# Fifteen features on the counted path: batch schedule, refills and tail loops rewritten for a gathered batch count independent of M

A Trainium2 kernel in raw Bass, reviewed for correctness before it was run.

## The reference

~~~python
import numpy as np
import jax
import jax.numpy as jnp
def _softmax(x, axis=-1):
    return jax.nn.softmax(x, axis=axis)
def _gelu(x):
    return jax.nn.gelu(x, approximate=True)
def _silu(x):
    return jax.nn.silu(x)
def _sigmoid(x):
    return jax.nn.sigmoid(x)
def _layernorm(x, axis=-1, eps=1e-05):
    m = jnp.mean(x, axis=axis, keepdims=True)
    v = jnp.var(x, axis=axis, keepdims=True)
    return (x - m) / jnp.sqrt(v + eps)
def _scatter_add(tgt, idx, src, axis=0):
    return tgt.at[idx].add(src)
def _segment_sum(src, seg, n):
    return jax.ops.segment_sum(src, seg, n)
kernel_name = 'mk_rec_standalone_d1_rec_r8_12985b'
def setup_inputs(seed: int=0):
    np.random.seed(seed)
    _w = jnp.asarray
    def _rec_inputs():
        import jax
        import jax.numpy as jnp
        _rk = jax.random.key(seed)
        r_ids = jax.random.randint(jax.random.fold_in(_rk, 1), (512, 32, 20), 0, 12500, jnp.int32)
        r_lengths = jax.random.randint(jax.random.fold_in(_rk, 2), (512, 32), 0, 21, jnp.int32)
        return (r_ids, r_lengths)
    r_ids, r_lengths = _rec_inputs()
    def _L0_rec_setup():
        import jax, jax.numpy as jnp
        import numpy as np
        B, F, V, L, E = (512, 32, 12500, 20, 64)
        key = jax.random.key(seed)
        k1, k2, k3 = jax.random.split(key, 3)
        ids = jax.random.randint(k1, (B, F, L), 0, V, dtype=jnp.int64)
        lengths = jax.random.randint(k2, (B, F), 0, L + 1, dtype=jnp.int64)
        tables = jax.random.normal(k3, (F, V, E), dtype=jnp.float32) * 0.02
        return {'ids': ids, 'lengths': lengths, 'tables': tables}
    _L0_rec_all = _L0_rec_setup()
    _L0_rec_in = {k: v for k, v in _L0_rec_all.items() if k in ('tables',)}
    del _L0_rec_all
    return {'r_ids': r_ids, 'r_lengths': r_lengths, 'L0_rec_tables': _L0_rec_in['tables']}
def reference(r_ids, r_lengths, L0_rec_tables):
    import jax
    import jax.numpy as jnp
    def _L0_rec_ref(ids, lengths, tables):
        import jax, jax.numpy as jnp
        import numpy as np
        B, F, V, L, E = (512, 32, 12500, 20, 64)
        F_, V_, E_ = tables.shape
        Bq, _, L_ = ids.shape
        flat = tables.reshape(F_ * V_, E_)
        offs = jnp.arange(F_, dtype=ids.dtype)[None, :, None] * V_
        emb = flat[ids + offs]
        mask = (jnp.arange(L_) < lengths[..., None]).astype(emb.dtype)
        pooled = jnp.einsum('bfle,bfl->bfe', emb, mask)
        out = pooled.reshape(Bq, F_ * E_)
        return jnp.nan_to_num(out)
    y = _L0_rec_ref(r_ids, r_lengths, L0_rec_tables)
    return y
_drawn_inputs = setup_inputs
def setup_inputs(seed=0):
    import zlib
    import numpy as np
    out = dict(_drawn_inputs(seed))
    spreads = {}
    factors = {}
    for name, (base, spread) in spreads.items():
        noise = np.random.default_rng([zlib.crc32(name.encode()), seed]).standard_normal(out[name].shape)
        drawn = base * np.exp(spread * noise) if base else spread * noise
        out[name] = jnp.asarray(drawn.astype(out[name].dtype))
    for name, factor in factors.items():
        out[name] = (out[name] * factor).astype(out[name].dtype)
    return out
~~~

## The kernel before

This version passed the check below.

~~~python
from contextlib import ExitStack
import concourse.bass as bass
from concourse import mybir
P = 128
M = 14
TRIO = 3
GROUP = 2 * TRIO
SETS = 3
PARTS = 3
CHUNKS = 7
PER_CHUNK = 6
LAG = 3
SLOW = 2
BUFFERS = 4
FIFTH = (0, 2, 1, 3, 4)
UP = (True, True, False, False, True)
BUFFER = (0, 1, 0, 2, 3)
SLOTS = len(BUFFER)
NEXT = ((2, 0), (1, 1), (0, 1), (3, 1), (4, 1))
SKIP = 1 << 22
DMA_SCRATCH = 15 * 1024
FMAX = 3.4028234663852886e38
MAGIC = 12582912.0
ALU = mybir.AluOpType
ACT = mybir.ActivationFunctionType
F32 = mybir.dt.float32
F16 = mybir.dt.float16
BF16 = mybir.dt.bfloat16
I32 = mybir.dt.int32
U8 = mybir.dt.uint8
AX_X = mybir.AxisListType.X
def geometry(B, V):
    J = -(-V // P)
    HALF = B // 2
    return J, HALF, 1 + CHUNKS * PER_CHUNK
def build_embedding_bag(nc, ids, lengths, tables, lookup_ids, lookup_lengths, lookup_place, ramps, triangle,
                        out_counted, out_gathered):
    B, F, L = ids.shape
    _, V, E = tables.shape
    J, HALF, GROUPS = geometry(B, V)
    G = F - M
    BLOCKS = B // P
    TILES = BLOCKS * G
    RANKS = TILES * P
    RECORD = L + 1
    WIDE = J * TRIO
    JC = J // CHUNKS
    CE = JC * E
    PADDED = GROUPS * GROUP
    N = M * 2 * GROUPS
    EXTRA = TILES - M * SLOTS
    TAKES = [M + (1 if k < EXTRA else 0) for k in range(SLOTS)]
    by_fifth = sorted(range(SLOTS), key=lambda k: FIFTH[k])
    FIRST = [sum(TAKES[m] for m in by_fifth[:FIFTH[k]]) for k in range(SLOTS)]
    COLUMN = [sum(TAKES[:k]) for k in range(SLOTS)]
    assert 0 <= EXTRA <= SLOTS and all(UP[:EXTRA]) and J % CHUNKS == 0 and PADDED >= HALF
    assert TRIO * L <= 64 and WIDE <= 512 and HALF == 2 * P and 2 * PARTS * E <= 512
    assert (M - 1) * V + J * P <= F * V and F * V + SKIP < 1 << 24
    table_rows = tables.rearrange("f v e -> (f v) e")
    sorted_records = nc.dram_tensor("sorted_records", (RANKS, RECORD), I32, kind="Internal").ap()
    counted_rows = out_counted.rearrange("(m p) n -> p m n", p=P)
    with ExitStack() as ctx:
        def sb(name, shape, dt):
            return ctx.enter_context(nc.sbuf_tensor(name, shape, dt))
        def psum(name, shape, dt):
            return ctx.enter_context(nc.psum_tensor(name, shape, dt))
        def sem(name):
            return ctx.enter_context(nc.semaphore(name))
        counts = [sb(f"counts{h}", [P, J, PADDED], BF16) for h in range(2)]
        table = sb("table", [P, PARTS, J * E], F32)
        onehot_p = sb("onehot_p", [P, PER_CHUNK // 2 + 1, P, 2], BF16)
        onehot_j = sb("onehot_j", [P, PER_CHUNK + 1, WIDE], BF16)
        ramp = sb("ramp", [P, 2 * P + WIDE], F16)
        place = sb("place", [P, 2], F32)
        p_of = sb("p_of", [P, N], U8)
        p_now = sb("p_now", [P, 2, GROUPS], F16)
        j_of = sb("j_of", [P, N], F16)
        pooled = sb("pooled", [P, BLOCKS * E], F32)
        row_now = sb("row_now", [P, BUFFERS, RECORD], I32)
        rows = sb("rows", [P, BUFFERS, L * E], F32)
        summed = sb("summed", [P, SLOTS * E], F32)
        place_summed = sb("place_summed", [P, SLOTS], I32)
        gathered = sb("gathered", [P, SLOTS * E], F32)
        place_now = sb("place_now", [P, SLOTS], I32)
        depth = sb("depth", [P, TILES], I32)
        arrival = sb("arrival", [P, TILES], I32)
        zero = sb("zero", [P, 1], F32)
        is_nan = sb("is_nan", [P, max(BLOCKS, SLOTS) * E], U8)
        rank = summed[:].bitcast(I32)[:, 0:TILES]
        scratch = counts[1][:].rearrange("p a b -> p (a b)").bitcast(I32)
        at = [0]
        def piece(n, dt=I32):
            at[0] += n
            v = scratch[:, at[0] - n:at[0]]
            return v if dt == I32 else v.bitcast(dt)
        look_id, look_len = piece(N), piece(N)
        work_a, work_b = piece(N, F32), piece(N, F32)
        id_tile = piece(TILES * L).rearrange("p (k n) -> p k n", k=BLOCKS)
        len_tile = piece(TILES)
        first_row = piece(G * L).rearrange("p (f l) -> p f l", l=L)
        position = piece(G * L).rearrange("p (f l) -> p f l", l=L)
        masked = piece(G * L).rearrange("p (f l) -> p f l", l=L)
        value = piece(L + 1)
        last_rank = piece(TILES)
        length = piece(TILES, F32)
        has = piece((L + 1) * TILES, F32)
        until = piece((L + 1) * TILES, F32)
        before = piece(L + 1, F32)
        shift = piece(L + 1, F32)
        below = piece(L + 1, F32)
        rank_f, depth_f, arrival_f = piece(TILES, F32), piece(TILES, F32), piece(TILES, F32)
        halves = piece(P + L + 1).bitcast(F16)
        tri, has_sum, before_h = halves[:, 0:2 * P], halves[:, 2 * P:2 * P + L + 1], halves[:, 2 * P + L + 1:2 * (P + L + 1)]
        record_words = rows[:].rearrange("p s n -> p (s n)").bitcast(I32)[:, (BUFFERS * L * E - TILES * RECORD):]
        records = record_words.rearrange("p (t w) -> p t w", w=RECORD)
        pairs = [psum(f"pairs{s}", [P, 2, 512], F32) for s in range(SETS)]
        sums = [psum(f"sums{h}", [P, 512], F32) for h in range(2)]
        ramps_in = sem("ramps_in")
        lookups_in = sem("lookups_in")
        gather_ids_in = sem("gather_ids_in")
        iotas_done = sem("iotas_done")
        prepared = sem("prepared")
        table_in = [sem(f"table_in{c}") for c in range(CHUNKS)]
        table_landed = sem("table_landed")
        rest_done = sem("rest_done")
        parts_ready = sem("parts_ready")
        table_used = sem("table_used")
        onehots_ready = sem("onehots_ready")
        counted = sem("counted")
        counts_saved = sem("counts_saved")
        sums_done = sem("sums_done")
        sums_read = sem("sums_read")
        p_now_ready = sem("p_now_ready")
        clean_step = sem("clean_step")
        waited = sem("waited")
        pooled_ready = sem("pooled_ready")
        pooled_stored = sem("pooled_stored")
        pooled_free = sem("pooled_free")
        lengths_in = sem("lengths_in")
        length_counts = sem("length_counts")
        ranked = sem("ranked")
        records_ready = sem("records_ready")
        records_out = sem("records_out")
        records_gone = sem("records_gone")
        first_rows_in = sem("first_rows_in")
        depths_ready = sem("depths_ready")
        buffer_zeroed = [sem(f"buffer_zeroed{s}") for s in range(SLOTS)]
        row_now_in = [sem(f"row_now_in{s}") for s in range(SLOTS)]
        gathered_free = sem("gathered_free")
        fill_begun = sem("fill_begun")
        rows_in = [sem(f"rows_in{s}") for s in range(SLOTS)]
        added = sem("added")
        gathered_ready = sem("gathered_ready")
        gathered_stored = sem("gathered_stored")
        def group(f, h, c, i):
            return f * (2 * GROUPS) + c * PER_CHUNK + (h * GROUPS + i + 1)
        def buffer_p(i):
            return (0, 0) if i < 0 else (1 + i // 2, i % 2)
        def pair(h, i):
            return pairs[(h + i + 1) % SETS]
        def tile(b, k):
            return FIRST[k] + b if UP[k] else FIRST[k] + TAKES[k] - 1 - b
        def first_in_buffer(k):
            return BUFFER.index(BUFFER[k]) == k
        def known(n, below):
            return isinstance(n, int) and n < below
        block = ctx.enter_context(nc.Block())
        @block.sync
        def _(sp):
            sp.dma_start(look_id, lookup_ids).then_inc(lookups_in, 16)
            sp.dma_start(look_len, lookup_lengths).then_inc(lookups_in, 16)
            sp.dma_start(ramp[:], ramps).then_inc(ramps_in, 16)
            sp.dma_start(place[:], lookup_place).then_inc(ramps_in, 16)
            sp.sem_inc(pooled_free, 1)
            def load(f, c):
                src = table_rows[bass.ds(f * V, J * P), :].rearrange("(p j) e -> p (j e)", j=J)
                sp.dma_start(table[:, 0, c * CE:(c + 1) * CE], src[:, c * CE:(c + 1) * CE]).then_inc(table_in[c], 16)
            def report(f, c):
                sp.wait_ge(table_in[c], f * 16 + 16)
                sp.sem_inc(table_landed, 1)
            def store(f):
                sp.wait_ge(pooled_ready, f + 1)
                sp.dma_start(counted_rows[:, :, bass.ds(f * E, E)],
                             pooled[:].rearrange("p (m e) -> p m e", e=E)).then_inc(pooled_stored, 16)
                sp.wait_ge(pooled_stored, f * 16 + 16)
                sp.sem_inc(pooled_free, 1)
            for c in range(CHUNKS):
                load(0, c)
            for c in range(CHUNKS):
                report(0, c)
            with sp.Fori(1, M) as f:
                for c in range(CHUNKS):
                    if c < CHUNKS - 1:
                        sp.wait_ge(table_used, (f - 1) * (CHUNKS - 1) + (c + 1))
                    else:
                        sp.wait_ge(sums_done, 2 * f)
                    load(f, c)
                    if c:
                        report(f, c - 1)
                report(f, CHUNKS - 1)
                store(f - 1)
            store(M - 1)
        @block.gpsimd
        def _(pool):
            for out, pattern, base, by in (
                (value, [[1, L + 1]], 0, 0),
                (first_row, [[V, G], [0, L]], M * V, 0),
                (position, [[0, G], [1, L]], 0, 0),
                (records[:, :, L], [[P, TILES]], 0, 1),
            ) + tuple(
                (last_rank[:, COLUMN[k]:COLUMN[k] + TAKES[k]], [[P if UP[k] else -P, TAKES[k]]], tile(0, k) * P + P - 1, 0)
                for k in range(SLOTS)
            ):
                nc.gpsimd.iota(out, pattern=pattern, base=base, channel_multiplier=by).then_inc(iotas_done, 1)
            last_row = pool.to_reg(F * V - 1)
            pool.sem_inc(gathered_free, 1)
            pool.wait_ge(records_ready, 1)
            for t in range(TILES):
                nc.gpsimd.indirect_dma_start(
                    out=sorted_records, out_offset=bass.IndirectOffsetOnAxis(ap=rank[:, t:t + 1], axis=0),
                    in_=records[:, t, :], in_offset=None).then_inc(records_out, 16)
            pool.wait_ge(records_out, 16 * TILES)
            for k in range(SLOTS):
                if first_in_buffer(k):
                    nc.gpsimd.dma_start(row_now[:, BUFFER[k], :],
                                        sorted_records[tile(0, k) * P:(tile(0, k) + 1) * P, :]).then_inc(first_rows_in, 16)
            nc.gpsimd.memset(record_words, 0).then_inc(records_gone, 1)
            pool.wait_ge(records_gone, 1)
            pool.wait_ge(depths_ready, 1)
            pool.wait_ge(first_rows_in, 16 * BUFFERS)
            def gather(b, k):
                pool.wait_ge(buffer_zeroed[k], b + 1)
                refills = b if first_in_buffer(k) else b + 1
                if not known(refills, 1):
                    pool.wait_ge(row_now_in[k], refills * 16)
                pool.sem_inc(fill_begun, 1)
                n = pool.value_load(depth[0:1, bass.ds(b + COLUMN[k], 1)], min_val=1, max_val=L)
                with ExitStack() as deeper:
                    for l in range(L):
                        if l:
                            deeper.enter_context(pool.If(n > l))
                        nc.gpsimd.indirect_dma_start(
                            out=rows[:, BUFFER[k], l * E:(l + 1) * E], out_offset=None, in_=table_rows,
                            in_offset=bass.IndirectOffsetOnAxis(ap=row_now[:, BUFFER[k], l:l + 1], axis=0),
                            bounds_check=last_row, oob_is_err=False).then_inc(rows_in[k], 16)
            def put(b, slots):
                pool.wait_ge(gathered_ready, b + 1)
                pool.sem_inc(fill_begun, 1)
                for k in range(slots):
                    nc.gpsimd.indirect_dma_start(
                        out=out_gathered, out_offset=bass.IndirectOffsetOnAxis(ap=place_now[:, k:k + 1], axis=0),
                        in_=gathered[:, k * E:(k + 1) * E], in_offset=None).then_inc(gathered_stored, 16)
            def free_gathered(b):
                pool.wait_ge(gathered_stored, (b + 1) * (16 * SLOTS))
                pool.sem_inc(gathered_free, 1)
            for k in range(SLOTS):
                gather(0, k)
            with pool.Fori(1, M) as b:
                gather(b, 0)
                gather(b, 1)
                put(b - 1, SLOTS)
                gather(b, 2)
                gather(b, 3)
                free_gathered(b - 1)
                gather(b, 4)
            put(M - 1, SLOTS)
            for k in range(EXTRA):
                gather(M, k)
            free_gathered(M - 1)
            put(M, EXTRA)
            pool.wait_ge(gathered_stored, 16 * TILES)
        @block.scalar
        def _(act):
            act.dma_start(len_tile.rearrange("p (k f) -> p k f", k=BLOCKS),
                          lengths[:, M:F].rearrange("(k p) f -> p k f", p=P)).then_inc(lengths_in, 16)
            act.dma_start(tri, triangle).then_inc(lengths_in, 16)
            act.dma_start(id_tile, ids[:, M:F, :].rearrange("(k p) f l -> p k (f l)", p=P)).then_inc(gather_ids_in, 16)
            def save_counts(f, h, c, i):
                g = PER_CHUNK * c + (i + 1)
                act.wait_ge(counted, group(f, h, c, i) + 1)
                dst = counts[h][:, :, bass.ds(g * GROUP, GROUP)].rearrange("p j (t b) -> p t j b", t=2)
                src = pair(h, i)[:, :, 0:WIDE].rearrange("p t (j b) -> p t j b", b=TRIO)
                nc.scalar.activation(dst, src, ACT.Copy).then_inc(counts_saved, 1)
            def refill(b, k):
                act.wait_ge(added, b * SLOTS + (k + 1))
                n, later = NEXT[k]
                act.dma_start(row_now[:, BUFFER[k], :],
                              sorted_records[bass.ds(tile(b + later, n) * P, P), :]).then_inc(row_now_in[n], 16)
                nc.scalar.activation(rows[:, BUFFER[k], :], zero[:].to_broadcast([P, L * E]),
                                     ACT.Copy).then_inc(buffer_zeroed[n], 1)
            def feature(f, first):
                for h in range(2):
                    save_counts(f, h, 0, -1)
                    turns = {0: ((0, 2), (2, CHUNKS)), 1: ((0, 1), (1, CHUNKS - SLOW + 1), (CHUNKS - SLOW + 1, CHUNKS))}[h]
                    slots = {0: ((0,), ()), 1: ((1,), (2,), (3, 4))}[h]
                    for (lo, hi), ks in zip(turns, slots):
                        with act.Fori(lo, hi) as c:
                            for i in range(PER_CHUNK):
                                save_counts(f, h, c, i)
                        if not first:
                            for k in ks:
                                refill(f - 1, k)
            feature(0, True)
            with act.Fori(1, M) as f:
                feature(f, False)
            for k in range(SLOTS):
                if NEXT[k][1] == 0 or NEXT[k][0] < EXTRA:
                    refill(M - 1, k)
        @block.tensor
        def _(pe):
            def count(f, h, c, i):
                n = group(f, h, c, i)
                pe.wait_ge(onehots_ready, n + 1)
                free = n - (SETS - 2 if h == 0 and c == 0 and i < 1 else SETS - 1)
                if not known(free, 1):
                    pe.wait_ge(counts_saved, free)
                k, x = buffer_p(i)
                for t in range(2):
                    last = nc.tensor.matmul(pair(h, i)[:, t, 0:WIDE], onehot_p[64 * t:64 * t + 64, k, :, x],
                                            onehot_j[64 * t:64 * t + 64, i + 1, :], start=True, stop=True)
                last.then_inc(counted, 1)
            parts = table[:].bitcast(BF16).rearrange("p t (j e x) -> p t j e x", e=E, x=2)
            def multiply(h, j0, j1):
                for j in range(j0, j1):
                    for k in range(HALF // P):
                        last = nc.tensor.matmul(sums[h][:, k * PARTS * E:(k + 1) * PARTS * E],
                                                counts[h][:, j, k * P:(k + 1) * P], parts[:, :, j, :, 1],
                                                start=(j == 0 and k == 0), stop=(j == J - 1), skip_group_check=True)
                if j1 == J:
                    last.then_inc(sums_done, 1)
                elif h == 1 and j1 % JC == 0:
                    last.then_inc(table_used, 1)
            def phase(f, h, with_counts=True, with_products=True):
                if with_counts:
                    count(f, h, 0, -1)
                if with_products:
                    pe.wait_ge(counts_saved, group(f, h, 0, -1))
                    free = 2 * f + (h - 1)
                    if not known(free, 1):
                        pe.wait_ge(sums_read, free)
                for c in range(CHUNKS):
                    for i in range(PER_CHUNK):
                        if with_counts:
                            count(f, h, c, i)
                        if with_products:
                            if h == 1 and i == 0:
                                pe.wait_ge(parts_ready, f * CHUNKS + (c + 1))
                            multiply(1 - h, c * JC + i * JC // PER_CHUNK, c * JC + (i + 1) * JC // PER_CHUNK)
            pe.wait_ge(length_counts, 1)
            at_rank = pairs[0][:, 0, 0:L + 1]
            nc.tensor.matmul(at_rank, tri[:, 0:P], has_sum, start=True, stop=False)
            nc.tensor.matmul(at_rank, tri[:, P:2 * P], before_h, start=False, stop=True)
            nc.tensor.matmul(pairs[0][:, 1, 0:L + 1], tri[:, P:2 * P], before_h, start=True, stop=True).then_inc(ranked, 1)
            phase(0, 0, with_products=False)
            phase(0, 1)
            with pe.Fori(1, M) as f:
                for h in range(2):
                    phase(f, h)
            phase(M, 0, with_counts=False)
        @block.vector
        def _(dve):
            done = [0]
            def step(ins):
                done[0] += 1
                ins.then_inc(prepared, 1)
                dve.wait_ge(prepared, done[0])
            def rows_of_block(k):
                idx = records[:, k * G:(k + 1) * G, 0:L]
                lens = len_tile[:, k * G:(k + 1) * G].unsqueeze(2).to_broadcast([P, G, L])
                nc.vector.tensor_tensor(masked, position, lens, ALU.is_ge)
                step(nc.vector.tensor_tensor(idx, id_tile[:, k, :].rearrange("p (f l) -> p f l", l=L), first_row, ALU.add))
                step(nc.vector.scalar_tensor_tensor(out=idx, in0=masked, scalar=float(SKIP), in1=idx,
                                                    op0=ALU.mult, op1=ALU.add))
            def by_value(x):
                return x.rearrange("p (v t) -> p v t", t=TILES)
            def over_tiles(x):
                return x.unsqueeze(2).to_broadcast([P, L + 1, TILES])
            def count_lengths():
                step(nc.vector.tensor_scalar(length, len_tile, 0.0, float(L), ALU.max, ALU.min))
                step(nc.vector.tensor_tensor(by_value(has), length.unsqueeze(1).to_broadcast([P, L + 1, TILES]),
                                             over_tiles(value), ALU.is_equal))
                step(nc.vector.tensor_tensor_scan(until, has, has, 0.0, ALU.add, ALU.max))
                ends = by_value(until)[:, :, TILES - 1]
                nc.vector.memset(before[:, 0:1], 0.0)
                step(nc.vector.tensor_copy(before[:, 1:L + 1], ends[:, 0:L]))
                nc.vector.tensor_copy(before_h, before)
                nc.vector.tensor_tensor(has_sum, ends, before, ALU.subtract).then_inc(length_counts, 1)
            def rank_bags():
                dve.wait_ge(ranked, 1)
                step(nc.vector.scalar_tensor_tensor(out=shift, in0=pairs[0][:, 0, 0:L + 1], scalar=-1.0, in1=before,
                                                    op0=ALU.add, op1=ALU.subtract))
                nc.vector.tensor_copy(below, pairs[0][:, 1, 0:L + 1])
                step(nc.vector.tensor_tensor(by_value(until), by_value(until), over_tiles(shift), ALU.add))
                step(nc.vector.tensor_tensor(until, until, has, ALU.mult))
                step(nc.vector.tensor_reduce(out=rank_f, in_=until.rearrange("p (v t) -> p t v", t=TILES),
                                             axis=AX_X, op=ALU.add))
                nc.vector.tensor_copy(rank, rank_f).then_inc(records_ready, 1)
            def find_depths():
                fits = has[:, 0:TILES * L].rearrange("p (t l) -> p t l", l=L)
                step(nc.vector.tensor_tensor(fits, below[:, 1:L + 1].unsqueeze(1).to_broadcast([P, TILES, L]),
                                             last_rank.unsqueeze(2).to_broadcast([P, TILES, L]), ALU.is_le))
                step(nc.vector.tensor_reduce(out=depth_f, in_=fits, axis=AX_X, op=ALU.add))
                step(nc.vector.tensor_scalar(depth_f, depth_f, 1.0, None, ALU.max))
                for k in range(SLOTS):
                    mine = slice(COLUMN[k], COLUMN[k] + TAKES[k])
                    nc.vector.tensor_tensor_scan(arrival_f[:, mine], depth_f[:, mine], depth_f[:, mine], 0.0, ALU.add, ALU.max)
                step(nc.vector.tensor_copy(depth[:], depth_f))
                step(nc.vector.tensor_scalar(arrival[:], arrival_f, 16.0, None, ALU.mult))
                dve.sem_inc(depths_ready, 1)
            def columns_of_lookups():
                step(nc.vector.tensor_scalar(work_a, look_id, 1.0 / J, 0.5 / J - 0.5, ALU.mult, ALU.add))
                step(nc.vector.tensor_scalar(work_b, work_a, MAGIC, MAGIC, ALU.add, ALU.subtract))
                nc.vector.tensor_copy(p_of[:], work_b)
                step(nc.vector.scalar_tensor_tensor(out=work_a, in0=work_b, scalar=-float(J), in1=look_id,
                                                    op0=ALU.mult, op1=ALU.add))
                step(nc.vector.tensor_scalar(work_b, work_a, float(TRIO), place[:, 1:2], ALU.mult, ALU.add))
                step(nc.vector.scalar_tensor_tensor(out=j_of[:], in0=look_len, scalar=place[:, 0:1], in1=work_b,
                                                    op0=ALU.is_gt, op1=ALU.mult))
            ramp_twice = ramp[:, 0:2 * P].rearrange("p (n x) -> p n x", x=2)
            def onehots(f, h, c, i):
                n = group(f, h, c, i)
                free = n - (PER_CHUNK - 2) if i % 2 == 0 else n - (PER_CHUNK - 1)
                if not known(free, 1):
                    dve.wait_ge(counted, free)
                k, x = buffer_p(i)
                if i < 0:
                    nc.vector.tensor_scalar(onehot_p[:, k, :, x], ramp_twice[:, :, 0], p_of[:, bass.ds(n, 1)], None,
                                            ALU.is_equal)
                elif x == 0:
                    mine = p_now[:, h, bass.ds(c * PER_CHUNK + (i + 1), 2)]
                    nc.vector.tensor_tensor(onehot_p[:, k, :, :], ramp_twice,
                                            mine.unsqueeze(1).to_broadcast([P, P, 2]), ALU.is_equal)
                nc.vector.tensor_scalar(onehot_j[:, i + 1, :], ramp[:, 2 * P:], j_of[:, bass.ds(n, 1)], None,
                                        ALU.is_equal).then_inc(onehots_ready, 1)
            def start_half(f, h):
                nc.vector.tensor_copy(p_now[:, h, :], p_of[:, bass.ds(group(f, h, 0, -1), GROUPS)]).then_inc(p_now_ready, 1)
                onehots(f, h, 0, -1)
                dve.wait_ge(p_now_ready, 2 * f + (h + 1))
                dve.sem_inc(waited, 1)
            def upper_halves(t):
                return table[:, t, :].bitcast(BF16).rearrange("p (n x) -> p n x", x=2)[:, :, 1]
            def cut_rest(f, c, part, parts, k):
                sl = bass.ds(c * CE + part * CE // parts, CE // parts)
                if part == 0:
                    dve.wait_ge(table_landed, f * CHUNKS + c + 1)
                nc.vector.tensor_tensor(table[:, 1, sl], table[:, 0, sl], upper_halves(0)[:, sl],
                                        ALU.subtract).then_inc(rest_done, 1)
            def cut_low(f, c, part, parts, k):
                sl = bass.ds(c * CE + part * CE // parts, CE // parts)
                dve.wait_ge(rest_done, f * (CHUNKS + SLOW) + k + 1)
                cut = nc.vector.tensor_tensor(table[:, 2, sl], table[:, 1, sl], upper_halves(1)[:, sl], ALU.subtract)
                if part == parts - 1:
                    cut.then_inc(parts_ready, 1)
            def nan_to_num(y, x, k):
                w = x.shape[1]
                nc.vector.tensor_tensor(is_nan[:, 0:w], x, x, ALU.not_equal).then_inc(clean_step, 1)
                nc.vector.tensor_scalar(y, x, FMAX, -FMAX, ALU.min, ALU.max).then_inc(clean_step, 1)
                dve.wait_ge(clean_step, k * 2 + 2)
                dve.sem_inc(waited, 1)
                return nc.vector.copy_predicated(y, is_nan[:, 0:w], zero[:].to_broadcast([P, w]))
            def read_sums(f, h):
                dve.wait_ge(sums_done, 2 * f + (h + 1))
                if h == 0:
                    dve.wait_ge(pooled_free, f + 1)
                nc.vector.tensor_reduce(
                    out=pooled[:, 2 * h * E:2 * (h + 1) * E].rearrange("p (k e) -> p k e", e=E),
                    in_=sums[h][:, 0:2 * PARTS * E].rearrange("p (k t e) -> p k e t", t=PARTS, e=E),
                    axis=AX_X, op=ALU.add).then_inc(sums_read, 1)
            def clean_pooled(f, uses):
                dve.wait_ge(sums_read, 2 * f + 3)
                nan_to_num(pooled[:], pooled[:], uses).then_inc(pooled_ready, 1)
            def add_rows(b, k):
                rows_then = dve.value_load(arrival[0:1, bass.ds(b + COLUMN[k], 1)], min_val=16, max_val=16 * L * (M + 1))
                dve.wait_ge(rows_in[k], rows_then)
                nc.vector.tensor_reduce(out=summed[:, k * E:(k + 1) * E],
                                        in_=rows[:, BUFFER[k], :].rearrange("p (l e) -> p e l", e=E),
                                        axis=AX_X, op=ALU.add)
                nc.vector.tensor_copy(place_summed[:, k:k + 1], row_now[:, BUFFER[k], L:L + 1]).then_inc(added, 1)
            def clean_gathered(b, slots, uses):
                dve.wait_ge(added, b * SLOTS + slots)
                dve.wait_ge(gathered_free, b + 1)
                nc.vector.tensor_copy(place_now[:, 0:slots], place_summed[:, 0:slots])
                nan_to_num(gathered[:, 0:slots * E], summed[:, 0:slots * E], uses).then_inc(gathered_ready, 1)
            def chunk(f, h, c, *cut):
                for i in range(PER_CHUNK):
                    onehots(f, h, c, i)
                    if cut and i == 1:
                        cut_rest(f, *cut)
                    if cut and i == 4:
                        cut_low(f, *cut)
            def feature(f, first):
                start_half(f, 0)
                if first:
                    for c in range(LAG):
                        chunk(f, 0, c)
                else:
                    chunk(f, 0, 0)
                    add_rows(f - 1, 0)
                    with dve.Fori(1, LAG) as c:
                        chunk(f, 0, c)
                    read_sums(f - 1, 0)
                with dve.Fori(0, SLOW) as c:
                    chunk(f, 0, c * 2 + LAG, c, 0, 2, c * 2)
                    chunk(f, 0, c * 2 + (LAG + 1), c, 1, 2, c * 2 + 1)
                if first:
                    find_depths()
                else:
                    add_rows(f - 1, 1)
                start_half(f, 1)
                with dve.Fori(0, CHUNKS - SLOW) as c:
                    chunk(f, 1, c, c + SLOW, 0, 1, c + 2 * SLOW)
                if not first:
                    add_rows(f - 1, 2)
                    read_sums(f - 1, 1)
                with dve.Fori(CHUNKS - SLOW, CHUNKS) as c:
                    chunk(f, 1, c)
                if not first:
                    clean_pooled(f - 1, f * 2 - 2)
                    add_rows(f - 1, 3)
                    add_rows(f - 1, 4)
                    clean_gathered(f - 1, SLOTS, f * 2 - 1)
            nc.vector.memset(zero[:], 0.0)
            for s in range(BUFFERS):
                n = min(L * E, BUFFERS * L * E - TILES * RECORD - s * L * E)
                if n > 0:
                    nc.vector.memset(rows[:, s, 0:n], 0.0)
            dve.wait_ge(iotas_done, 4 + SLOTS)
            dve.wait_ge(lengths_in, 32)
            count_lengths()
            dve.wait_ge(gather_ids_in, 16)
            for k in range(BLOCKS):
                rows_of_block(k)
            rank_bags()
            for k in range(SLOTS):
                if first_in_buffer(k):
                    dve.sem_inc(buffer_zeroed[k], 1)
            dve.sem_inc(sums_read, 1)
            dve.wait_ge(ramps_in, 32)
            dve.wait_ge(lookups_in, 32)
            columns_of_lookups()
            feature(0, True)
            with dve.Fori(1, M) as f:
                feature(f, False)
            for k in range(SLOTS):
                add_rows(M - 1, k)
            clean_gathered(M - 1, SLOTS, 2 * M - 2)
            for k in range(EXTRA):
                add_rows(M, k)
            clean_gathered(M, EXTRA, 2 * M - 1)
            for h in range(2):
                read_sums(M - 1, h)
            clean_pooled(M - 1, 2 * M)
def kernel(r_ids, r_lengths, L0_rec_tables):
    import numpy as np
    import concourse.bacc as bacc
    from concourse.bass_utils import run_bass_kernel_spmd
    ids, lengths, tables = (np.ascontiguousarray(a) for a in (r_ids, r_lengths, L0_rec_tables))
    B, F, L = ids.shape
    _, V, E = tables.shape
    J, HALF, GROUPS = geometry(B, V)
    TILES = B // P * (F - M)
    def by_group(a):
        padded = np.zeros((2, GROUPS * GROUP, M, L), a.dtype)
        padded[:, :HALF] = a.reshape(2, HALF, M, L)
        there = np.zeros((2, 64, M, 2, GROUPS), a.dtype)
        there[:, :TRIO * L] = padded.reshape(2, GROUPS, 2, TRIO, M, L).transpose(2, 3, 5, 4, 0, 1).reshape(
            2, TRIO * L, M, 2, GROUPS)
        return there.reshape(P, M * 2 * GROUPS)
    place = np.zeros((2, 64, 2), np.float32)
    place[:, :, 0] = 1 << 20
    place[:, :TRIO * L, 0] = np.arange(TRIO * L) % L
    place[:, :TRIO * L, 1] = 1 + np.arange(TRIO * L) // L
    ramps = np.concatenate([np.arange(2 * P) // 2, 1 + np.arange(J * TRIO)]).astype(np.float16)
    arrays = {
        "ids": ids,
        "lengths": lengths,
        "tables": tables,
        "lookup_ids": by_group(ids[:, :M]),
        "lookup_lengths": by_group(np.broadcast_to(lengths[:, :M, None], (B, M, L))),
        "lookup_place": place.reshape(P, 2),
        "ramps": np.tile(ramps, (P, 1)),
        "triangle": np.concatenate([np.triu(np.ones((P, P)), 1), np.ones((P, P))], axis=1).astype(np.float16),
    }
    nc = bacc.Bacc("TRN2", target_bir_lowering=False, num_devices=1, dynamic_dma_scratch_size=DMA_SCRATCH)
    args = [nc.dram_tensor(n, a.shape, mybir.dt.from_np(a.dtype), kind="ExternalInput").ap()
            for n, a in arrays.items()]
    args.append(nc.dram_tensor("out_counted", (B, M * E), F32, kind="ExternalOutput").ap())
    args.append(nc.dram_tensor("out_gathered", (TILES * P, E), F32, kind="ExternalOutput").ap())
    build_embedding_bag(nc, *args)
    got = run_bass_kernel_spmd(nc, [arrays], core_ids=[0]).results[0]
    tiles = got["out_gathered"].reshape(B // P, F - M, P, E).transpose(0, 2, 1, 3).reshape(B, (F - M) * E)
    return np.concatenate([got["out_counted"], tiles], axis=1)
~~~

## The change

The kernel pools some features by one-hot counting on TensorE and the rest by indirect row gathers. This change moves one more feature to the counted path, so `M` is 15 and 68 gathered tiles remain. The gathered batches no longer number `M`: there are `FULL` full batches and one partial batch of `EXTRA` slots. The gpsimd, scalar and vector loops are rewritten so that any `FULL` from `M - 2` to `M` is served, with the partial batch inside a feature where one is left over.

~~~diff
--- before.py
+++ after.py
@@ -1,9 +1,9 @@
 from contextlib import ExitStack
 import concourse.bass as bass
 from concourse import mybir
 P = 128
-M = 14
+M = 15
 TRIO = 3
 GROUP = 2 * TRIO
 SETS = 3
 PARTS = 3
@@ -47,14 +47,14 @@
     JC = J // CHUNKS
     CE = JC * E
     PADDED = GROUPS * GROUP
     N = M * 2 * GROUPS
-    EXTRA = TILES - M * SLOTS
-    TAKES = [M + (1 if k < EXTRA else 0) for k in range(SLOTS)]
+    FULL, EXTRA = TILES // SLOTS, TILES % SLOTS
+    TAKES = [FULL + (1 if k < EXTRA else 0) for k in range(SLOTS)]
     by_fifth = sorted(range(SLOTS), key=lambda k: FIFTH[k])
     FIRST = [sum(TAKES[m] for m in by_fifth[:FIFTH[k]]) for k in range(SLOTS)]
     COLUMN = [sum(TAKES[:k]) for k in range(SLOTS)]
-    assert 0 <= EXTRA <= SLOTS and all(UP[:EXTRA]) and J % CHUNKS == 0 and PADDED >= HALF
+    assert 0 < EXTRA and M - 2 <= FULL <= M and J % CHUNKS == 0 and PADDED >= HALF
     assert TRIO * L <= 64 and WIDE <= 512 and HALF == 2 * P and 2 * PARTS * E <= 512
     assert (M - 1) * V + J * P <= F * V and F * V + SKIP < 1 << 24
     table_rows = tables.rearrange("f v e -> (f v) e")
     sorted_records = nc.dram_tensor("sorted_records", (RANKS, RECORD), I32, kind="Internal").ap()
@@ -252,23 +252,24 @@
                         in_=gathered[:, k * E:(k + 1) * E], in_offset=None).then_inc(gathered_stored, 16)
             def free_gathered(b):
                 pool.wait_ge(gathered_stored, (b + 1) * (16 * SLOTS))
                 pool.sem_inc(gathered_free, 1)
-            for k in range(SLOTS):
-                gather(0, k)
-            with pool.Fori(1, M) as b:
-                gather(b, 0)
-                gather(b, 1)
-                put(b - 1, SLOTS)
-                gather(b, 2)
-                gather(b, 3)
-                free_gathered(b - 1)
-                gather(b, 4)
-            put(M - 1, SLOTS)
-            for k in range(EXTRA):
-                gather(M, k)
-            free_gathered(M - 1)
-            put(M, EXTRA)
+            def batch(b, slots, first=False):
+                for k in range(slots):
+                    if k == 2 and not first:
+                        put(b - 1, SLOTS)
+                    if k == 4 and not first:
+                        free_gathered(b - 1)
+                    gather(b, k)
+                if not first and slots < 3:
+                    put(b - 1, SLOTS)
+                if not first and slots < SLOTS:
+                    free_gathered(b - 1)
+            batch(0, SLOTS, first=True)
+            with pool.Fori(1, FULL) as b:
+                batch(b, SLOTS)
+            batch(FULL, EXTRA)
+            put(FULL, EXTRA)
             pool.wait_ge(gathered_stored, 16 * TILES)
         @block.scalar
         def _(act):
             act.dma_start(len_tile.rearrange("p (k f) -> p k f", k=BLOCKS),
@@ -287,26 +288,32 @@
                 act.dma_start(row_now[:, BUFFER[k], :],
                               sorted_records[bass.ds(tile(b + later, n) * P, P), :]).then_inc(row_now_in[n], 16)
                 nc.scalar.activation(rows[:, BUFFER[k], :], zero[:].to_broadcast([P, L * E]),
                                      ACT.Copy).then_inc(buffer_zeroed[n], 1)
-            def feature(f, first):
+            def feature(f, served):
                 for h in range(2):
                     save_counts(f, h, 0, -1)
                     turns = {0: ((0, 2), (2, CHUNKS)), 1: ((0, 1), (1, CHUNKS - SLOW + 1), (CHUNKS - SLOW + 1, CHUNKS))}[h]
                     slots = {0: ((0,), ()), 1: ((1,), (2,), (3, 4))}[h]
                     for (lo, hi), ks in zip(turns, slots):
                         with act.Fori(lo, hi) as c:
                             for i in range(PER_CHUNK):
                                 save_counts(f, h, c, i)
-                        if not first:
-                            for k in ks:
+                        for k in ks:
+                            if served and (not isinstance(f, int) or refilled(f - 1, k)):
                                 refill(f - 1, k)
-            feature(0, True)
-            with act.Fori(1, M) as f:
-                feature(f, False)
-            for k in range(SLOTS):
-                if NEXT[k][1] == 0 or NEXT[k][0] < EXTRA:
-                    refill(M - 1, k)
+            def refilled(b, k):
+                n, later = NEXT[k]
+                return b < TAKES[k] and b + later < TAKES[n]
+            feature(0, False)
+            with act.Fori(1, min(M, FULL)) as f:
+                feature(f, True)
+            for f in range(min(M, FULL), M):
+                feature(f, True)
+            for b in range(M - 1, FULL + 1):
+                for k in range(SLOTS):
+                    if refilled(b, k):
+                        refill(b, k)
         @block.tensor
         def _(pe):
             def count(f, h, c, i):
                 n = group(f, h, c, i)
@@ -469,9 +476,9 @@
             def clean_pooled(f, uses):
                 dve.wait_ge(sums_read, 2 * f + 3)
                 nan_to_num(pooled[:], pooled[:], uses).then_inc(pooled_ready, 1)
             def add_rows(b, k):
-                rows_then = dve.value_load(arrival[0:1, bass.ds(b + COLUMN[k], 1)], min_val=16, max_val=16 * L * (M + 1))
+                rows_then = dve.value_load(arrival[0:1, bass.ds(b + COLUMN[k], 1)], min_val=16, max_val=16 * L * (FULL + 1))
                 dve.wait_ge(rows_in[k], rows_then)
                 nc.vector.tensor_reduce(out=summed[:, k * E:(k + 1) * E],
                                         in_=rows[:, BUFFER[k], :].rearrange("p (l e) -> p e l", e=E),
                                         axis=AX_X, op=ALU.add)
@@ -487,39 +494,43 @@
                     if cut and i == 1:
                         cut_rest(f, *cut)
                     if cut and i == 4:
                         cut_low(f, *cut)
-            def feature(f, first):
+            def feature(f, slots):
+                first = isinstance(f, int) and f == 0
                 start_half(f, 0)
                 if first:
                     for c in range(LAG):
                         chunk(f, 0, c)
                 else:
                     chunk(f, 0, 0)
-                    add_rows(f - 1, 0)
+                    if slots > 0:
+                        add_rows(f - 1, 0)
                     with dve.Fori(1, LAG) as c:
                         chunk(f, 0, c)
                     read_sums(f - 1, 0)
                 with dve.Fori(0, SLOW) as c:
                     chunk(f, 0, c * 2 + LAG, c, 0, 2, c * 2)
                     chunk(f, 0, c * 2 + (LAG + 1), c, 1, 2, c * 2 + 1)
                 if first:
                     find_depths()
-                else:
+                elif slots > 1:
                     add_rows(f - 1, 1)
                 start_half(f, 1)
                 with dve.Fori(0, CHUNKS - SLOW) as c:
                     chunk(f, 1, c, c + SLOW, 0, 1, c + 2 * SLOW)
                 if not first:
-                    add_rows(f - 1, 2)
+                    if slots > 2:
+                        add_rows(f - 1, 2)
                     read_sums(f - 1, 1)
                 with dve.Fori(CHUNKS - SLOW, CHUNKS) as c:
                     chunk(f, 1, c)
                 if not first:
                     clean_pooled(f - 1, f * 2 - 2)
-                    add_rows(f - 1, 3)
-                    add_rows(f - 1, 4)
-                    clean_gathered(f - 1, SLOTS, f * 2 - 1)
+                    for k in range(3, slots):
+                        add_rows(f - 1, k)
+                    dve.wait_ge(pooled_ready, f)
+                    clean_gathered(f - 1, slots, f * 2 - 1)
             nc.vector.memset(zero[:], 0.0)
             for s in range(BUFFERS):
                 n = min(L * E, BUFFERS * L * E - TILES * RECORD - s * L * E)
                 if n > 0:
@@ -537,20 +548,23 @@
             dve.sem_inc(sums_read, 1)
             dve.wait_ge(ramps_in, 32)
             dve.wait_ge(lookups_in, 32)
             columns_of_lookups()
-            feature(0, True)
-            with dve.Fori(1, M) as f:
-                feature(f, False)
-            for k in range(SLOTS):
-                add_rows(M - 1, k)
-            clean_gathered(M - 1, SLOTS, 2 * M - 2)
-            for k in range(EXTRA):
-                add_rows(M, k)
-            clean_gathered(M, EXTRA, 2 * M - 1)
+            feature(0, 0)
+            with dve.Fori(1, min(M, FULL + 1)) as f:
+                feature(f, SLOTS)
+            for f in range(FULL + 1, M):
+                feature(f, EXTRA)
+            uses = 2 * M - 2
+            for b in range(M - 1, FULL + 1):
+                slots = SLOTS if b < FULL else EXTRA
+                for k in range(slots):
+                    add_rows(b, k)
+                clean_gathered(b, slots, uses)
+                uses += 1
             for h in range(2):
                 read_sums(M - 1, h)
-            clean_pooled(M - 1, 2 * M)
+            clean_pooled(M - 1, uses)
 def kernel(r_ids, r_lengths, L0_rec_tables):
     import numpy as np
     import concourse.bacc as bacc
     from concourse.bass_utils import run_bass_kernel_spmd
~~~

## The check

The check is the build for the chip, then a run in the instruction-level simulator with its race detector on. The run must end, and the outputs must be finite and agree with the reference within bounds. The ways it can end:

A. it passes
B. a data race: two accesses to the same memory (SBUF, PSUM or DRAM) that nothing orders, a PSUM bank conflict among them
C. a semaphore race: a wait that different increments can meet, or an increment or clear that is not ordered with a wait and can change what the wait sees
D. deadlock or hang: instructions wait on each other for ever, whether the build finds the cycle, the simulator stops, or the run times out
E. NaN or inf turns up in an output or on the way
F. wrong values: finite, but they differ from the reference by more than the check allows
G. a read of memory that was never written or still holds another tile's data, or an access out of bounds
H. the build refuses the kernel: no space, an operand or instruction that the hardware rules do not allow, or a check of the builder such as low-precision accumulation
I. the chip stops the program with an error

## The review, before the run

Constants: G = 17, TILES = 68, FULL = 13, EXTRA = 3, TAKES = [14, 14, 14, 13, 13], FIRST = [0, 28, 14, 42, 55], COLUMN = [0, 14, 28, 42, 55], N = 1290. The new assert holds, since 13 <= 13 <= 15.

**Descending extra slot.** The old `all(UP[:EXTRA])` is gone, and slot 2 now runs downward with 14 tiles. `tile(b, 2)` goes from 27 to 14, which is exactly its share. The `last_rank` iota uses the same `tile(0, k)` and step. Slots 3 and 4 end at tiles 42 and 67.

**Refills (ACT).** `Fori(1, 13)` serves b = 0..11 for every slot, and all the successors exist.
- Feature 13 refills slots 0, 1 and 2 of b = 12. Slots 3 and 4 fail `refilled`.
- Feature 14 refills only `(13, 0)`, which feeds slot 2 of batch 13.
- The trailing `range(14, 14)` is empty.

`buffer_zeroed[0]`, `[1]` and `[2]` each reach 14, which is what `gather(13, k)` waits for. `row_now_in[2]` reaches 14·16 = 224 and `row_now_in[0]` reaches 13·16, both as waited.

**Deadlock in the last batch.** This is the place that deserves the least trust. Pool runs gather(13,0), gather(13,1), `put(12, SLOTS)`, gather(13,2), `free_gathered(12)`, `put(13, 3)`.
- DVE feature 14 does `add_rows(13, 0)` first, raising `added` to 66.
- ACT's `refill(13, 0)` waits for 66, and gather(13,2) waits for that refill.
- `put(12)` needs `gathered_ready` 13, given at the end of DVE feature 13.
- `clean_gathered(13, 3, ...)` needs `added` 65 + 3 = 68 and `gathered_free` 14 = 1 + 13 frees. Pool supplies the last free after gather(13,2).

There is no cycle. `gathered_stored` ends at 13·80 + 48 = 1088 = 16·68.

**clean_step and is_nan.** Features 1..14 use counts 0..27, and the final `clean_pooled(M - 1, uses)` uses 28. Each call adds two, so the waits are exact. With three slots, no `add_rows` stands between `clean_pooled` and `clean_gathered`. The new `dve.wait_ge(pooled_ready, f)` orders the reuse of `is_nan`, and `pooled_ready` is f at that point. At the tail, `clean_pooled` waits `sums_read` 31 = 1 + 30. Those increments come from reductions issued after the previous `copy_predicated`, so the next use of `is_nan` is ordered too.

**Counted path.** The last PE phase waits `counts_saved` 1290 = 15·86 and `sums_read` 29 = 1 + 28. Final `read_sums` waits `sums_done` 29 and 30, both produced. `pooled_free` 15 comes from `store(13)` in SP's f = 14 trip, which needs nothing later from DVE.

**Dynamic indices.** DVE reaches arrival column 12 + 55 = 67 in the loop, and 13, 27, 41 in feature 14. Pool also reaches 67. `arrival` is at most 16·20·14 = 4480, equal to the new `max_val`. The last table load ends at 14·12500 + 12544 = 187544 rows, inside 400000.

**Space.** Scratch pieces sum to 11037 words of the 12642 in `counts[1]`. The SBUF tensors sum to 213022 bytes, about 213280 with 32-byte padding. The Trainium skill, page "SBUF — State Buffer", gives 224 KiB active less the descriptor scratch. With 15 KiB of scratch that is 214016, so it fits with little to spare. PSUM still uses eight banks.

**Aliases.** `rank` takes 68 words of `summed`, which `add_rows` writes only after the scatters. `records` takes 1428 words at the end of `rows`. The DVE memsets cover the other 3692 words (1280 + 1280 + 1132), and Pool clears the rest. `find_depths` finishes with scratch before `start_half(0, 1)` lets ACT overwrite it.

**Host and numerics.** Output shapes follow M: (512, 960) and (8704, 64), with G = 17 in the final reshape. Ids plus SKIP stay below 2^24. The three-part table split and the exact integer ranks are unchanged.

What remains is the narrow SBUF margin and the rewritten tails, and the counts above close both.

Chances: A 0.87, B 0.03, C 0.01, D 0.03, E 0.005, F 0.015, G 0.01, H 0.025, I 0.005.

Forecast: A.

## The result

The version passed the check.

## An earlier try

An earlier version of this change failed with a data race:

~~~text
RaceCondition: Single-core race (core 0)
WRITE(is_nan) without proper synchronization with prior op READ(is_nan) which is DVE instruction #2553, but this WRITE is only synchronized with DVE instructions through #2552.
Prior Instruction I-6781 : DVE CopyPredicated out=[dt.float32@pooled_set:[[256, 128], [1, 256]]] in=[dt.uint8@is_nan_set:[[320, 128], [1, 256]], dt.float32@zero_set:[[1, 128], [0, 256]]]  update:S[pooled_ready]++1
Current Instruction I-6785 : DVE TensorTensor out=[dt.uint8@is_nan_set:[[320, 128], [1, 192]]] in=[dt.float32@summed_set:[[320, 128], [1, 192]], dt.float32@summed_set:[[320, 128], [1, 192]]] op=AluOpType.not_equal  update:S[clean_step]++1
~~~

From that version to this one:

~~~diff
--- before.py
+++ after.py
@@ -528,6 +528,7 @@
                     clean_pooled(f - 1, f * 2 - 2)
                     for k in range(3, slots):
                         add_rows(f - 1, k)
+                    dve.wait_ge(pooled_ready, f)
                     clean_gathered(f - 1, slots, f * 2 - 1)
             nc.vector.memset(zero[:], 0.0)
             for s in range(BUFFERS):
~~~

## Which parts matter

Each of these was run through the same check:

- the change without its part at lines 56 to 270 (from `assert 0 <= EXTRA <= SLOTS and all(UP[:EXTRA]) and J % CHUNKS == 0 and`) of the kernel before: was refused by the build ("AssertionError:  /   line 602, in kernel: build_embedding_bag(nc, *args) /   line 56, in build_embedding_bag: assert 0 <= EXTRA <= SLOTS and all(UP[:EXTRA]) and J % CHUNKS == 0 and PADDED >= HALF")
- the change without its part at lines 513 to 552 (from `add_rows(f - 1, 2)`) of the kernel before: was refused by the build ("IndexError: For AP AP { tensor: Py(0x7f870194e160), offset: Int(0), ap: BoxedI64Pairs([[68, 128], [1, 68]]), const_val: None, runtime_checks: RuntimeChecks(None), dep_tracking_offset: None }, index DynSlice(start=RuntimeValue(val=BinaryOp(left=RuntimeValue(val=RegisterHandles(handles=(RegisterHandle(name="DVE_DVE___fori_5387_i_snap_5390", engine=DVE),)), min_val=1, max_val=14, guaranteed_mod_val=0, out_of_modulus=1), right=RuntimeValue(val=54, min_val=54, max_val=54, guaranteed_mod_val=0, out_of_modulus=54), op=add), min_val=55, max_val=68, guaranteed_mo")

## Why

**The mask `is_nan`.** This place decides the result, because the earlier try failed there. `clean_pooled` ends in a `copy_predicated` that reads `is_nan` and carries `.then_inc(pooled_ready, 1)`. `clean_gathered` then overwrites `is_nan` with its `not_equal`. Both run on DVE, and the report shows that the detector does not accept program order there as enough.

With five slots, `add_rows(f - 1, 3)` and `add_rows(f - 1, 4)` stand between the two. `dve.wait_ge(added, b * SLOTS + slots)` therefore waits for an instruction issued after the `copy_predicated`, which covers it. The kernel before had only that form in its features, and it passed.

At f = 14 the call has slots = 3, so `range(3, slots)` is empty. The wait asks for 13·5 + 3 = 68, and `add_rows(13, 2)` supplies that above `clean_pooled`. The last instruction waited for is then the clamp, through `clean_step`, one before the read. The report agrees: "only synchronized with DVE instructions through #2552", the reader being #2553. Its write covers 192 = 3·64 columns, a width that only the three-slot batch has.

The added `dve.wait_ge(pooled_ready, f)` closes it. `clean_pooled(13)` gives the fourteenth increment and f is 14. By count, f - 1 would already be met and would leave the race, while f + 1 would wait for a `clean_pooled` later in the same queue. Neither was run.

The opposite reuse needs no new line. `clean_pooled` waits `sums_read` 2f + 3, and the reductions that reach that value are issued after the previous `clean_gathered`.

**The DVE loop bound.** Slots 3 and 4 have 13 tiles. `Fori(1, min(M, FULL + 1))` runs f = 1..13, so slot 4 reads `arrival` columns 55 to 67 of 68. With the part at lines 513 to 552 left out, the build refused an index with min_val=55, max_val=68. That is the old bound with f up to 14.

**The assert.** With the part from line 56 left out, `EXTRA` is already 3. The old `all(UP[:EXTRA])` fails on `UP[2]`, and the build stops there. The new code permits a descending slot to take the extra tile because `tile`, `last_rank` and the refill all use `TAKES[k]`: slot 2 walks from 27 down to 14.

**Refills.** `refilled` asks whether this slot and its successor both still have a tile. At b = 12 it keeps slots 0, 1 and 2, and at b = 13 only slot 0. `buffer_zeroed[0]`, `[1]` and `[2]` then each reach 14, as `gather(13, k)` asks. Dropping `refill(13, 0)` would leave Pool waiting at `gather(13, 2)` by that count (not run).

**Last batch.** Pool's order is gathers 0 and 1, `put(12)`, gather 2, `free_gathered(12)`, `put(13, 3)`. `put(12)` needs only the end of DVE's feature 13. Gather 2 needs ACT's `refill(13, 0)`, which needs `added` 66, raised by `add_rows(13, 0)` early in feature 14. `clean_gathered(13, 3)` comes later on DVE and needs the free that follows gather 2. No wait points back.

**What is not settled.** Both runs with a part left out stopped in the build, so they test neither the Pool order nor the refills; those rest on the counts and the pass. Of the new code, only FULL = 13, EXTRA = 3 with M = 15 was run. The branches for FULL equal to M - 1 or M, and for fewer than three slots, were not run.

## On a chip

No chip run is shown. The page "VectorE: DVE Perf Modes" of the Trainium skill reports that back-to-back DVE instructions without a semaphore gave stale read-after-write results on trn2, but it measures no overwrite after a read, so how the earlier try would behave on a chip is open. Nothing shown settles the kernel's speed there either, including what the extra wait on `pooled_ready` costs in the thirteen full trips.

## The review in hindsight

The forecast was right. The deciding step was the sentence that with three slots "no `add_rows` stands between `clean_pooled` and `clean_gathered`", followed by naming `dve.wait_ge(pooled_ready, f)` as what orders the reuse of `is_nan`. The earlier try, which lacked only that line, raced on exactly that pair. The review also checked the reuse in the other direction, though only at the tail.

Its column count, 12 + 55 = 67, is borne out by the build's refusal of 68 when the old DVE part is kept.

One modest flaw is the ranking. It named the last batch's possible deadlock as the place deserving least trust, while the place that had really failed was the mask, whose order in the partial batch hangs on a single line. It also left unsaid that full batches get the same order from the wait on `added`, which is why the partial batch alone needed a new wait.

## What to carry to other kernels

When a loop body gains a variant that skips some instructions, find the waits that ordered scratch reuse only because a skipped instruction carried their increment. Work out which instruction supplies the awaited value in the short variant; if it stands before the last reader and no other wait or drain covers that reader, the overwrite needs its own wait or an explicit drain, even on one engine, as on DVE here. When shares become unequal, also check each loop's last trip against the smallest share, since the build here refused an index one past the end.
